# A change to a kernel

A Trainium2 kernel in raw Bass. Each change is traced through the code before it is run; then its result is given, and at the end why.

## The inputs

From the reference program:

~~~python
kernel_name = 'mk_rec_standalone_d1_rec_r8_67ad18'
~~~

The reference program's inputs, by name, type and shape:

~~~text
r_coords: float32 [2048, 10, 2]
r_region_idx: int32 [2048, 10]
r_poi_idx: int32 [2048, 10]
r_car_idx: int32 [2048]
r_week_idx: int32 [2048]
r_time_idx: int32 [2048]
L0_rec_region_tbl: float32 [1250, 8]
L0_rec_poi_tbl: float32 [64, 4]
L0_rec_car_tbl: float32 [62500, 16]
L0_rec_week_tbl: float32 [7, 3]
L0_rec_time_tbl: float32 [1440, 8]
L0_rec_W_rp: float32 [12, 32]
L0_rec_b_rp: float32 [32]
L0_rec_W_co: float32 [2, 8]
L0_rec_b_co: float32 [8]
L0_rec_conv_w: float32 [3, 40, 32]
L0_rec_conv_b: float32 [32]
L0_rec_Wih0: float32 [1024, 59]
L0_rec_Whh0: float32 [1024, 256]
L0_rec_bih0: float32 [1024]
L0_rec_bhh0: float32 [1024]
L0_rec_Wih1: float32 [1024, 256]
L0_rec_Whh1: float32 [1024, 256]
L0_rec_bih1: float32 [1024]
L0_rec_bhh1: float32 [1024]
L0_rec_W1: float32 [256, 512]
L0_rec_b1: float32 [512]
L0_rec_W2: float32 [512, 1024]
L0_rec_b2: float32 [1024]
L0_rec_W3: float32 [1024, 512]
L0_rec_b3: float32 [512]
~~~

## The kernel

This version passes the check below. Parts that the changes do not touch are left out, as marked.

~~~python
from contextlib import ExitStack
import concourse.bass as bass
from concourse import mybir
F32 = mybir.dt.float32
F32R = mybir.dt.float32r
F16 = mybir.dt.float16
BF16 = mybir.dt.bfloat16
I32 = mybir.dt.int32
ALU = mybir.AluOpType
ACT = mybir.ActivationFunctionType
AX = mybir.AxisListType
P = 128
# ... lines 13 to 16 left out
DMA = 16
# ... lines 18 to 30 left out
class Cell:
    def __init__(self, layer, t, counts, bank0, before, slots=None, first=False, last=False, batch=None,
# ... lines 33 to 41 left out
        self.tile, self.half, self.rec, self.split = counts
        self.bank0 = bank0
        self.before = before
# ... lines 45 to 64 left out
    return Cell(layer, t, base.counts(layer, t), bank0, before, first=(t == 0), last=(layer == 1 and t == last_t),
                batch=base.batch, x_part=x_part)
# ... lines 67 to 79 left out
def stages(eng, nbatch, steps):
# ... lines 81 to 85 left out
    def body(n, following):
# ... lines 87 to 91 left out
        with eng.Fori(0, steps - 6) as u:
            t = snap(u + 4)
            even, odd = snap(t % 2), snap((u + 1) % 2)
            tile, half = snap(base.tiles + u * 8 + 22), snap(base.halves + u * 2 + 6)
            rec = snap(base.recs + u * 2 + 4)
            yield "cell", Cell(0, t, (tile + 8, half + 2, rec + 2, half + 2), bank, (1, tile), slots=(odd, even),
                               batch=n, x_part=2)
            yield "cell", Cell(1, None, (tile, half, rec, rec + 2), bank, (0, tile + 16), slots=(even, odd))
# ... lines 100 to 111 left out
        before = (0, base.tiles + tiles)
# ... lines 113 to 139 left out
def build(nc, d):
    B, T, _ = d["r_coords"].shape
    REG, D_REG = d["region_tbl"].shape
    POI, D_POI = d["poi_tbl"].shape
# ... lines 144 to 156 left out
    K1, K2, O = D1 // P, D2 // P, D3 // P
    STEPS = T - TAPS + 1
    NB = B // NCOL
    GR = NCOL // P
# ... lines 161 to 170 left out
    assert K1 == 4 and K2 == 8 and O == 4
    assert NCOL // SIDES * T == POI_PIECES * NCOL
    BIASES = 4 * M + K2
    with ExitStack() as ctx:
        def sb(name, shape, dt, stack=ctx):
            return stack.enter_context(nc.sbuf_tensor(name, shape, dt))
        def sem(name):
            return ctx.enter_context(nc.semaphore(name))
# ... lines 179 to 210 left out
        b12 = sb("b12", [P, K2], F32)
        head_sum = sb("head_sum", [P, D3], F32)
        one_col = sb("one_col", [P, 1], F32)
        b2_col = sb("b2_col", [P, K2], F32)
# ... lines 215 to 260 left out
        with ExitStack() as before_layer1:
            w_nat.extend(sb(f"w_nat{i}", [P, M, H], F32, before_layer1) for i in (1, 2))
            w12_t = sb("w12_t", [P, K2, H + 1], F32, before_layer1)
        layer_buffers(1)
        with ExitStack() as before_head:
            w3 = sb("w3", [P, K2, D3], F32, before_head)
# ... lines 267 to 276 left out
        proj_in, conv_w_in = sem("proj_in"), sem("conv_w_in")
        week_tbl_in, b1_in = sem("week_tbl_in"), sem("b1_in")
        w1_in, w2_in, w3_in, b3_in = (sem("w1_in"), [sem(f"w2_in{i}") for i in range(W2_PARTS)], sem("w3_in"),
                                       sem("b3_in"))
        rows_first_in = [sem("rows_even_in"), sem("rows_odd_in")]
        rows_in = [sem("rows0_in"), sem("rows1_in")]
        emb_rows_in = sem("emb_rows_in")
        zeroed, proj_zeroed, proj_t_zeroed, block_zeroed = (sem("zeroed"), sem("proj_zeroed"), sem("proj_t_zeroed"),
                                                           sem("block_zeroed"))
        small_zeroed, small_step, small_ready = sem("small_zeroed"), sem("small_step"), sem("small_ready")
        small_turned, small_put = sem("small_turned"), sem("small_put")
        ident_zero, ident_ready = sem("ident_zero"), sem("ident_ready")
        idx_step, idx_ready = sem("idx_step"), sem("idx_ready")
        number_ready, week_number_ready = sem("number_ready"), sem("week_number_ready")
        week_step, week_put, week_copied = sem("week_step"), sem("week_put"), sem("week_copied")
        poi_step, poi_hot_put, poi_acc = sem("poi_step"), sem("poi_hot_put"), sem("poi_acc")
        poi_row_put, poi_spread_step, poi_spread_ready = sem("poi_row_put"), sem("poi_spread_step"), sem("poi_spread_ready")
        poi_spread_acc = sem("poi_spread_acc")
        poi_part_step, poi_part_put, poi_block_put = sem("poi_part_step"), sem("poi_part_put"), sem("poi_block_put")
        poi_sum_step, poi_put = sem("poi_sum_step"), sem("poi_put")
        coords_put = sem("coords_put")
        prep, row_max_done = sem("prep"), sem("row_max_done")
        bias_step, b2_put, bias_ready = sem("bias_step"), sem("b2_put"), sem("bias_ready")
        w_scaled, wx_scaled = [sem(f"w_scaled{i}") for i in range(3)], sem("wx_scaled")
        wh_acc, wh_hi_put, wh_lo_put = sem("wh_acc"), sem("wh_hi_put"), sem("wh_lo_put")
        wx_copied = sem("wx_copied")
        wx_acc, wx_hi_put, wx_lo_put = sem("wx_acc"), sem("wx_hi_put"), sem("wx_lo_put")
        emb_copied = sem("emb_copied")
        proj_turned, proj_put = sem("proj_turned"), sem("proj_put")
        band_acc, band_put = sem("band_acc"), sem("band_put")
        conv_bias_acc, conv_bias_put = sem("conv_bias_acc"), sem("conv_bias_put")
        w1_turned, w1_put, b1_turned = sem("w1_turned"), sem("w1_put"), sem("b1_turned")
# ... lines 309 to 315 stand in the diff
        first_turned, first_turned_put = sem("first_turned"), sem("first_turned_put")
        turned, turned_put = [sem("turned0"), sem("turned1")], [sem("turned0_put"), sem("turned1_put")]
        emb_turned, emb_act, emb_step, emb_ready = sem("emb_turned"), sem("emb_act"), sem("emb_step"), sem("emb_ready")
        emb_gates_acc, emb_gates_put = sem("emb_gates_acc"), sem("emb_gates_put")
        emb_gates_f_put = sem("emb_gates_f_put")
        conv_acc = sem("conv_acc")
        relu_done, neg_done, tanh_done = sem("relu_done"), sem("neg_done"), sem("tanh_done")
        elu_step, conv_hi_put, conv_lo_put = sem("elu_step"), sem("conv_hi_put"), sem("conv_lo_put")
        x_put = [sem("x0_put"), sem("x1_put"), sem("x2_put")]
        x_second_put = sem("x_second_put")
        def both(name):
            return [sem(f"{name}{layer}") for layer in range(2)]
        gate_acc, gate_act = both("gate_acc"), both("gate_act")
        gate_sum = sem("gate_sum")
        ig_done, fc_done, c_done, tanh_c_done = both("ig_done"), both("fc_done"), both("c_done"), both("tanh_c_done")
        h_full_done, h_hi_done, h_done = both("h_full_done"), both("h_hi_done"), both("h_done")
        last_step = sem("last_step")
        y_acc, y_put, y_free, y_out = sem("y_acc"), sem("y_put"), sem("y_free"), sem("y_out")
        ahead = 2
        OPENING_TILES = 6
        OWN_STEPS = (WIN, T - WIN)
        tables = {"region": d["region_tbl"], "poi": d["poi_tbl"], "car": d["car_tbl"], "time": d["time_tbl"]}
        EMB_PARTS = [[(j, g, i) for i, g in enumerate((GATE_I, GATE_G, GATE_O))] for j in range(HK)]
        EMB_PARTS.append([(j, GATE_F, 2 * j) for j in range(HK)])
        EMB_BEFORE = (0, 3, 6)
        EMB_FIRST = [(j, g, (0, 2, 3)[i % 3]) for i, (j, g, _) in enumerate(sum(EMB_PARTS, []))]
        EMB_BY_DVE = EMB_BEFORE[-1]
        QUARTERS = [(k, q) for k in range(HK) for q in range(2)]
        WX_BANKS = (0, 1, 3, 2)
        SPREAD_BANKS = (0, 1, 3, 2, 0)
        ACC, AUX = ([bank[:, b, :] for b in range(4)] for bank in (acc, aux))
        WH_BANKS = ((AUX[0], AUX[1], ACC[3], AUX[0]), (AUX[2], AUX[0], AUX[3], ACC[3]),
# ... lines 348 to 374 left out
        def put_pair(eng, s):
            for k in range(PAIR):
                put = x_put[1] if s else (x_put[0], x_second_put)[k]
                for part, made, places in ((conv_hi, conv_hi_put, (0, 2)), (conv_lo, conv_lo_put, (1,))):
                    eng.wait_ge(made, s + 1)
                    for half in range(2):
                        row = (half * PAIR + k) * D_CONV
                        for q in places:
                            eng.dma_start(x_in[q * Q:(q + 1) * Q, s * PAIR + k, half * HALF:(half + 1) * HALF]
# ... lines 384 to 387 left out
        def _(sp):
            def load(out, src, loaded):
                sp.dma_start(out, src, allow_slow_non_contiguous=True).then_inc(loaded, DMA)
            def rows_of(k, begin, end):
                return d[k].rearrange("(g p) t -> p g t", p=P)[:, begin:end, :]
# ... lines 393 to 428 left out
            load(w3[:, :, :], d["W3"].rearrange("(k p) n -> p k n", p=P), w3_in)
# ... lines 430 to 458 left out
        def _(pool):
# ... lines 460 to 468 left out
                               channel_multiplier=1, allow_small_or_imprecise_dtypes=True).then_inc(number_ready, 1)
            pool.wait_ge(number_ready, SIDES)
            nc.gpsimd.memset(poi_spread_f[:, :, :], 0.0).then_inc(poi_spread_step, 1)
            for side in range(SIDES):
                half = poi_spread_f[:, :, side * POI:(side + 1) * POI]
                pool.wait_ge(poi_spread_step, side + 1)
                nc.gpsimd.affine_select(out=half, in_=half, compare_op=ALU.not_equal, fill=1.0,
                                        base=-side * POI_PIECES, pattern=[[-1, POI_PIECES], [0, POI]],
                                        channel_multiplier=1).then_inc(poi_spread_step, 1)
            pool.wait_ge(poi_spread_step, 1 + SIDES)
            nc.gpsimd.tensor_copy(poi_spread[:, :, :], poi_spread_f[:, :, :]).then_inc(poi_spread_ready, 1)
            nc.gpsimd.iota(week_number[:, :], pattern=[[1, WEEK]], base=0, channel_multiplier=0,
                           allow_small_or_imprecise_dtypes=True).then_inc(week_number_ready, 1)
            nc.gpsimd.memset(proj_t[:, :], 0.0).then_inc(proj_t_zeroed, 1)
            nc.gpsimd.memset(poi_block[:, :, :, :], 0.0).then_inc(block_zeroed, 1)
            nc.gpsimd.memset(wx_rep[:, :, 3:7, D_EMB:Q], 0.0).then_inc(wx_copied, 1)
            nc.gpsimd.memset(emb[:, :, 0, D_EMB:Q], 0.0).then_inc(zeroed, 1)
            pool.wait_ge(zeroed, 1)
            def pace(n, cells):
                base = Base(n - 1, STEPS, plain)
                for layer, t in cells:
                    begin, tiles = (base.tile(t), 8) if t < STEPS else (Base(n, STEPS, plain).tile(t - STEPS),
                                                                        6 if t == STEPS else 8)
                    for k in range(tiles):
                        yield layer, begin + k + 1
            def week_lookup():
                rows = [P, NB * GR, D_WEEK, WEEK]
                pool.wait_ge(week_step, 1)
                pool.wait_ge(week_tbl_in, DMA)
                nc.gpsimd.tensor_tensor(week_part[:, :, :, :], week_hot[:, :, :].unsqueeze(2).to_broadcast(rows),
                                        week_tbl[:, :, :].rearrange("p w d -> p d w").unsqueeze(1).to_broadcast(rows),
# ... lines 500 to 505 stand in the diff
                                            ).then_inc(week_step if day + 1 < WEEK else week_put, 1)
            def poi_parts():
                pool.wait_ge(poi_tbl_in, SIDES * DMA)
                rest = poi_tbl
                for k in range(3):
                    nc.gpsimd.tensor_copy(poi_part[:, k, :], rest[:, :] if k == 0 else poi_rest[:, k - 1, :]
                                          ).then_inc(poi_part_put, 1)
                    if k < 2:
                        pool.wait_ge(poi_part_put, k + 1)
# ... lines 515 to 533 stand in the diff
                    if tiles is not None:
                        at = next(tiles, None)
                        if at is not None:
                            pool.wait_ge(gate_acc[at[0]], at[1])
                def gather(k, out, rows, landed):
                    wait_tile()
                    pool.indirect_dma_start(out, None, tables[k], bass.IndirectOffsetOnAxis(ap=rows, axis=0)
                                            ).then_inc(landed, DMA)
                def gather_steps(begin, end, poi, landed):
                    for t in range(begin, end):
                        for g in range(GR):
                            gather("region", feat[:, g, t, 0:D_REG], idx["region"][:, n * GR + g, t:t + 1], landed)
                            if poi:
                                gather("poi", feat[:, g, t, D_REG:D_REG + D_POI],
                                       idx["poi"][:, n * GR + g, t:t + 1], landed)
                def copy_coords():
                    nc.gpsimd.tensor_copy(feat[:, :, :, D_REG + D_POI:D_FEAT],
                                          coords[:, n * GR:(n + 1) * GR, :].rearrange("p g (t c) -> p g t c", c=2)
                                          ).then_inc(coords_put, 1)
                def gather_emb(begin, end):
                    for g in range(begin, end):
                        for k, at, cols in (("car", CAR_AT, slice(0, D_CAR)),
                                            ("time", TIME_AT, slice(D_CAR + D_WEEK, D_EMB))):
                            at += n * GR + g
                            gather(k, emb[:, g, 0, cols], small_idx[:, at:at + 1], emb_rows_in)
                def copy_emb():
                    pool.wait_ge(week_put, 1)
                    nc.gpsimd.tensor_copy(emb[:, :, 0, D_CAR:D_CAR + D_WEEK], week_rows[:, n * GR:(n + 1) * GR, :]
                                          ).then_inc(week_copied, 1)
                    pool.wait_ge(week_copied, n + 1)
                    pool.wait_ge(emb_rows_in, (n + 1) * (2 * GR * DMA))
                    nc.gpsimd.tensor_copy(emb[:, :, 1:4, :],
                                          emb[:, :, 0, :].unsqueeze(2).to_broadcast([P, GR, 3, Q])
                                          ).then_inc(emb_copied, 1)
                if n == 0:
                    pool.wait_ge(idx_ready, 1)
# ... lines 570 to 591 stand in the diff
                    if n == 1:
                        pool.wait_ge(later_coords_in, DMA)
                    copy_coords()
                    pool.wait_ge(emb_turned, n)
                    if n == 1:
                        pool.wait_ge(idx_ready, 3)
                    begun = list(pace(n, [(0, 3), (1, 2), (0, 4), (1, 3), (0, 5), (1, 4)]))
                    rows = GR * (2 + 2 * WIN)
                    tiles = (begun[i * len(begun) // rows] for i in range(rows))
                    gather_emb(0, GR)
                    gather_steps(0, WIN, True, rows_in[0])
                    tiles = None
                    copy_emb()
                    tiles = pace(n, [(1, 5), (0, 7), (1, 6), (0, 8)])
                    gather_steps(WIN, T, True, rows_in[1])
        @block.scalar
        def _(act):
            def load(out, src, loaded):
                act.dma_start(out, src, allow_slow_non_contiguous=True).then_inc(loaded, DMA)
            nc.scalar.preload_act_table(ACT.Sigmoid)
            load(idx_raw["region"][:, 0:GR, :], d["r_region_idx"].rearrange("(g p) t -> p g t", p=P)[:, 0:GR, :],
                 first_idx_in)
            load(b1_nat[:, :], d["b1"].rearrange("(k p) -> k p", p=P), b1_in)
            act.wait_ge(small_zeroed, 1)
            for k, at in (("car", CAR_AT), ("time", TIME_AT), ("week", DAY_AT)):
                load(small_raw[at:at + NB * GR, :], d[f"r_{k}_idx"].rearrange("(g p) -> g p", p=P), small_idx_in)
            load(poi_flat[:, :], d["r_poi_idx"][0:NCOL, :].rearrange("b t -> (b t)").rearrange("(r n) -> r n", n=NCOL),
                 poi_flat_in)
            for side in range(SIDES):
                load(poi_tbl[side * POI:(side + 1) * POI, :], d["poi_tbl"], poi_tbl_in)
            def put_proj():
                act.wait_ge(proj_turned, 1)
# ... lines 624 to 627 left out
            def scale_rows(i, begin=0, end=M):
                layer = 0 if i == 0 else 1
                act.wait_ge(prep, (4, 9)[layer])
                for m in range(begin, end):
# ... lines 632 to 643 left out
            def put_wh_hi(i, begin=0, end=len(QUARTERS)):
                for a in range(begin, end):
# ... lines 646 to 655 left out
            def put_head_hi(a):
                act.wait_ge(head_acc, a + 1)
# ... lines 658 to 684 left out
            def cell_acts(s):
                layer = s.layer
                for j in range(HK):
                    if layer == 1:
                        act.wait_ge(h_done[1], ahead + s.half + j - 1)
# ... lines 690 to 702 left out
                    act.wait_ge(c_done[layer], s.half + j + 1)
                    nc.scalar.activation(tanh_c[layer][:, j, :], cell_c[layer][:, j, :], ACT.Tanh
                                         ).then_inc(tanh_c_done[layer], 1)
            def final_acts(s):
                for p, (j, cols) in enumerate(FINAL_PARTS):
                    act.wait_ge(h_done[1], ahead + s.half + j - 1)
                    for i, g in enumerate(s.gates):
                        if g == GATE_O:
                            act.wait_ge(c_done[1], s.half + p + 1)
# ... lines 712 to 732 left out
            for m in range(6, K2):
# ... lines 734 to 780 left out
        def _(dve):
# ... lines 782 to 792 left out
            def indices(i, k, rows, groups, loaded):
                dve.wait_ge(*loaded)
                raw, wrap = idx_raw[k][:, groups, :], idx_wrap[:, groups, :]
                nc.vector.tensor_scalar(wrap, raw, 0.0, float(rows), ALU.is_lt, ALU.mult).then_inc(idx_step, 1)
                dve.wait_ge(idx_step, 2 * i + 1)
                nc.vector.tensor_tensor(wrap, wrap, raw, ALU.add).then_inc(idx_step, 1)
# ... lines 799 to 801 left out
            def small_indices():
                dve.wait_ge(small_idx_in, 3 * DMA)
                dve.wait_ge(small_step, 6)
                nc.vector.tensor_scalar(small_wrap[:, :], small_raw[:, :], 0.0, small_rows[:, 0:1], ALU.is_lt, ALU.mult
                                        ).then_inc(small_step, 1)
                dve.wait_ge(small_step, 7)
                nc.vector.tensor_tensor(small_wrap[:, :], small_wrap[:, :], small_raw[:, :], ALU.add
# ... lines 809 to 826 left out
            def row_scales(layer):
# ... lines 828 to 840 left out
                nc.vector.tensor_scalar(row_scale[:, layer, :].bitcast(I32), bits, -1.0, float(SCALE_FROM),
                                        ALU.mult, ALU.add).then_inc(prep, 1)
                nc.vector.tensor_scalar(unscale[:, layer, :].bitcast(I32), bits, float(-UNSCALE_BY), None,
                                        ALU.add).then_inc(prep, 1)
                dve.wait_ge(prep, steps + 4)
            def scale_wx():
                dve.wait_ge(wx_in, DMA)
                nc.vector.tensor_tensor(wx_nat[:, :, 0:D_X], wx_nat[:, :, 0:D_X],
                                        row_scale[:, 0, :].unsqueeze(2).to_broadcast([P, M, D_X]), ALU.mult
                                        ).then_inc(wx_scaled, 1)
            def put_wh_lo(i, begin=0, end=len(QUARTERS)):
                for a in range(begin, end):
                    k, q = QUARTERS[a]
                    cols = slice(q * NCOL, (q + 1) * NCOL)
                    dve.wait_ge(wh_hi_put, 4 * i + a + 1)
                    nc.vector.tensor_tensor(wh[:, i, LO, k, cols], WH_BANKS[i][a], wh[:, i, HI, k, cols],
                                            ALU.subtract).then_inc(wh_lo_put, 1)
            def put_wx_lo():
                for b in range(4):
                    out, rows = (wx, 3 * Q) if b < 2 else (we, 4 * Q)
                    cols = slice(b % 2 * NCOL, (b % 2 + 1) * NCOL)
                    dve.wait_ge(wx_hi_put, b + 1)
                    nc.vector.tensor_tensor(out[2 * Q:rows, cols], aux[2 * Q:rows, WX_BANKS[b], :],
                                            out[2 * Q:rows, cols].bitcast(F32), ALU.subtract).then_inc(wx_lo_put, 1)
            def put_band():
                dve.wait_ge(band_acc, 1)
                nc.vector.tensor_copy(conv_band[:, :], aux[0:KF, 0, 0:P]).then_inc(band_put, 1)
            def put_conv_bias():
                dve.wait_ge(conv_bias_acc, 1)
                nc.vector.tensor_copy(conv_bias[:, :], aux[:, 1, P:P + 1]).then_inc(conv_bias_put, 1)
                dve.wait_ge(conv_bias_put, 1)
                nc.vector.tensor_scalar(conv_bias_neg[:, :], conv_bias[:, :], -1.0, None, ALU.mult
                                        ).then_inc(conv_bias_put, 1)
            def add_biases():
                dve.wait_ge(bias_turned, 1)
                bias = acc[:, 2, 0:4 * M].rearrange("p (l i m) -> p l i m", l=2, i=2)
                nc.vector.tensor_copy(gate_bias[:, :, :], bias[:, :, 0, :]).then_inc(bias_step, 1)
                nc.vector.tensor_copy(b2_col[:, :], acc[:, 2, 4 * M:BIASES]).then_inc(b2_put, 1)
                dve.wait_ge(bias_step, 1)
                nc.vector.tensor_tensor(gate_bias[:, :, :], gate_bias[:, :, :], bias[:, :, 1, :], ALU.add
                                        ).then_inc(bias_ready, 1)
            def add_head_bias():
# ... lines 883 to 888 stand in the diff
                                        ALU.subtract).then_inc(head_low_put, 1)
            def put_w1():
                dve.wait_ge(w1_turned, 2)
                nc.vector.tensor_copy(w1_t[:, 2:4, 0:H], acc[:, 1, :].rearrange("p (k a) -> p k a", k=2)
                                      ).then_inc(w1_put, 1)
            def poi_indices():
                dve.wait_ge(poi_flat_in, DMA)
                nc.vector.tensor_scalar(poi_wrap[:, :], poi_flat[:, :], 0.0, float(POI), ALU.is_lt, ALU.mult
                                        ).then_inc(poi_step, 1)
                dve.wait_ge(poi_step, 1)
                nc.vector.tensor_tensor(poi_wrap[:, :], poi_wrap[:, :], poi_flat[:, :], ALU.add).then_inc(poi_step, 1)
                dve.wait_ge(poi_step, 2)
                nc.vector.tensor_scalar(poi_row[:, :], poi_wrap[:, :], 0.0, float(POI - 1), ALU.max, ALU.min
                                        ).then_inc(poi_row_put, 1)
            def poi_one_hot(begin, end):
                dve.wait_ge(number_ready, SIDES)
                columns = poi_hot[:, :, :].rearrange("p b t -> p (b t)")
                for i in range(begin, end):
                    dve.wait_ge(poi_spread_acc, i + 1)
                    nc.vector.tensor_scalar(columns[:, i * NCOL:(i + 1) * NCOL], spread_bank(i), poi_number[:, 0:1], None,
                                            ALU.is_equal).then_inc(poi_hot_put, 1)
            def put_poi_block():
                dve.wait_ge(block_zeroed, 1)
                dve.wait_ge(poi_part_put, 3)
                for side in range(SIDES):
                    rows = slice(side * POI, (side + 1) * POI)
                    nc.vector.tensor_copy(poi_block[rows, side, :, :], poi_part[rows, :, :]).then_inc(poi_block_put, 1)
            def put_poi():
                dve.wait_ge(poi_acc, 1)
                rows = aux[:, 2, 0:GR * T * 3 * D_POI].rearrange("p (r s q f) -> p r s q f", s=SIDES, q=3, f=D_POI)
                nc.vector.tensor_copy(poi_sum[:, :, :, :], rows[:, :, :, 2, :]).then_inc(poi_sum_step, 1)
                dve.wait_ge(poi_sum_step, 1)
                nc.vector.tensor_tensor(poi_sum[:, :, :, :], poi_sum[:, :, :, :], rows[:, :, :, 1, :], ALU.add
# ... lines 922 to 924 left out
                for side in range(SIDES):
                    nc.vector.tensor_tensor(feat[:, side * groups:(side + 1) * groups, :, D_REG:D_REG + D_POI],
                                            poi_sum[:, :, side, :].rearrange("p (g t) f -> p g t f", g=groups),
                                            rows[:, :, side, 0, :].rearrange("p (g t) f -> p g t f", g=groups),
                                            ALU.add).then_inc(poi_put, 1)
            def elu(chunk, cols, out, free):
                dve.wait_ge(tanh_done, chunk + 1)
                nc.vector.tensor_scalar(neg_part[:, cols], tanh_part[:, cols], -1.0, 1.0, ALU.mult, ALU.add
# ... lines 933 to 936 left out
                nc.vector.scalar_tensor_tensor(neg_part[:, cols], tanh_part[:, cols], 2.0, neg_part[:, cols],
                                               ALU.mult, ALU.mult).then_inc(elu_step, 1)
                dve.wait_ge(elu_step, chunk * 4 + 3)
                dve.wait_ge(relu_done, chunk + 1)
                nc.vector.tensor_tensor(relu_part[:, cols], relu_part[:, cols], neg_part[:, cols], ALU.add
# ... lines 942 to 957 left out
            def add_embeddings(s, j, g):
                dve.wait_ge(gate_acc[0], s.tile + s.place(j, g) + 1)
                nc.vector.tensor_tensor(gates[0][:, j, g, :], acc[:, s.bank(j, g), :], emb_gates[:, g * HK + j, :],
                                        ALU.add).then_inc(gate_sum, 1)
# ... lines 962 to 965 left out
            def update_c(s, layer, j):
# ... lines 967 to 975 left out
                if s.first:
                    nc.vector.tensor_tensor(c, i_gate, g_gate, ALU.mult).then_inc(c_done[layer], 1)
                else:
                    nc.vector.tensor_tensor(ig[:, j, :], i_gate, g_gate, ALU.mult).then_inc(ig_done[layer], 1)
                if not s.first:
# ... lines 981 to 983 left out
                    nc.vector.tensor_tensor(c, f_gate, c, ALU.mult).then_inc(fc_done[layer], 1)
                    dve.wait_ge(ig_done[layer], s.rec + (j + 1))
                    dve.wait_ge(fc_done[layer], s.rec + (j + 1))
                    nc.vector.tensor_tensor(c, c, ig[:, j, :], ALU.add).then_inc(c_done[layer], 1)
            def update_h(s, layer, j):
# ... lines 989 to 991 left out
                dve.wait_ge(tanh_c_done[layer], s.half + (j + 1))
                if s.last:
                    last = s.batch * HK + j
                    nc.vector.tensor_tensor(h_full[:, j, :], o_gate, th, ALU.mult).then_inc(last_step, 1)
# ... lines 996 to 1003 left out
                nc.vector.tensor_tensor(h_full[:, j, :], o_gate, th, ALU.mult).then_inc(h_full_done[layer], 1)
                nc.vector.tensor_tensor(hi, o_gate, th, ALU.mult).then_inc(h_hi_done[layer], 1)
# ... lines 1006 to 1008 left out
            def copy_emb_gates(begin, end):
                for i in range(begin, end):
# ... lines 1011 to 1036 left out
            def add_y(n, begin, end):
                if begin == 0:
                    dve.wait_ge(y_free, n + 1)
                for g in range(begin, end):
                    dve.wait_ge(y_acc, n * GR + g + 1)
                    nc.vector.tensor_tensor(y[:, g, :], aux[:, g, :], b_head[:, :], ALU.add).then_inc(y_put, 1)
            def final_cell(s):
                for p, (j, cols) in enumerate(FINAL_PARTS):
# ... lines 1045 to 1049 left out
                    nc.vector.tensor_tensor(ig[:, j, cols], i_gate, g_gate, ALU.mult).then_inc(ig_done[1], 1)
# ... lines 1051 to 1053 left out
                    nc.vector.tensor_tensor(c, f_gate, c, ALU.mult).then_inc(fc_done[1], 1)
                    dve.wait_ge(ig_done[1], s.rec + (p + 1))
                    dve.wait_ge(fc_done[1], s.rec + (p + 1))
                    nc.vector.tensor_tensor(c, c, ig[:, j, cols], ALU.add).then_inc(c_done[1], 1)
                    dve.wait_ge(gate_act[1], acts + 4)
                    dve.wait_ge(tanh_c_done[1], s.half + (p + 1))
                    hi = h_last[:, HI, j, cols]
                    nc.vector.tensor_tensor(hi, o_gate, th, ALU.mult).then_inc(last_step, 1)
                    nc.vector.tensor_tensor(h_full[:, j, cols], o_gate, th, ALU.mult).then_inc(last_step, 1)
                    dve.wait_ge(last_step, FINAL_LAST + p * 2 + 2)
                    nc.vector.tensor_tensor(h_last[:, LO, j, cols], h_full[:, j, cols], hi.bitcast(F32), ALU.subtract
                                            ).then_inc(h_done[1], 1)
            indices(0, "region", REG, slice(0, GR), (first_idx_in, DMA))
            put_w1()
            small_indices()
            poi_indices()
            row_maxima(0)
            row_scales(0)
            put_small()
            scale_wx()
            week_one_hot()
            poi_one_hot(0, 3)
            put_poi_block()
            poi_one_hot(3, POI_PIECES)
            row_maxima(1)
            put_poi()
            put_band()
            put_conv_bias()
            row_maxima(2)
            put_wx_lo()
            row_scales(1)
            put_wh_lo(0)
            add_biases()
            elu(0, slice(0, HALF), (0, slice(0, HALF)), ())
# ... lines 1088 to 1093 stand in the diff
            update_c(first, 0, 1)
            copy_emb_gates(2, 4)
# ... lines 1096 to 1102 stand in the diff
            cell(second)
            put_wh_lo(2)
            dve.wait_ge(x_second_put, HALVES_DMAS * DMA)
            later = slice(GR, NB * GR)
# ... lines 1107 to 1112 stand in the diff
            cell(fifth)
            dve.wait_ge(head_bias_acc, 1)
            dve.wait_ge(b3_in, DMA)
            nc.vector.tensor_tensor(b_head[:, :], aux[:, 0, :], b3_row[:, :], ALU.add).then_inc(head_bias_put, 1)
            for stage in stages(dve, NB, STEPS):
                kind = stage[0]
                if kind == "turn_emb":
                    split_emb(stage[1])
                elif kind == "conv":
                    n, c = stage[1:]
                    if c == 0:
                        free = [(i, x_count(i, n - 1)) for i in (0, 1)]
                    else:
                        free = []
                    elu(chunk_of(n, c), slice(0, NCOL), (c, slice(0, NCOL)), free)
                elif kind == "cell":
                    final_cell(stage[1]) if stage[1].final else cell(stage[1])
                elif kind == "head":
                    n = stage[1]
                    add_y(n, 0 if not isinstance(n, int) else GR // 2, GR)
        @block.tensor
        def _(pe):
            def product_w12(m):
                pe.wait_ge(w2_in[m * W2_PARTS // K2], DMA)
                if m >= 4:
                    pe.wait_ge(w12_put, m - 3)
                for k in range(K1):
                    mm = nc.tensor.matmul(acc[:, (m + 2) % 4, 0:H + 1], w2[:, k, m * P:(m + 1) * P], w1_t[:, k, :],
                                          start=(k == 0), stop=(k == K1 - 1))
                mm.then_inc(w12_acc, 1)
            def turn_wh(i, free, begin=0):
                for a, ready in enumerate(free, begin):
# ... lines 1145 to 1185 left out
                nc.tensor.matmul(aux[:, 1, P:P + 1], conv_w[:, :, :].rearrange("k s o -> k (s o)"), proj_bias[:, :],
                                 start=True, stop=True).then_inc(conv_bias_acc, 1)
            def spread_poi(begin, end):
                pe.wait_ge(poi_spread_ready, 1)
                pe.wait_ge(poi_row_put, 1)
                for i in range(begin, end):
                    if i == 3:
                        pe.wait_ge(small_put, 1)
                    elif i == 4:
                        pe.wait_ge(poi_hot_put, 1)
                    nc.tensor.matmul(spread_bank(i), poi_spread[:, i, :], poi_row[:, :], start=True, stop=True
                                     ).then_inc(poi_spread_acc, 1)
            def poi_rows():
                pe.wait_ge(poi_block_put, SIDES)
                pe.wait_ge(poi_hot_put, POI_PIECES)
                width = SIDES * 3 * D_POI
                for g in range(GR // SIDES):
                    for t in range(T):
                        at = (g * T + t) * width
                        mm = nc.tensor.matmul(aux[:, 2, at:at + width], poi_hot[:, g * P:(g + 1) * P, t],
                                              poi_block[:, :, :, :].rearrange("k s q f -> k (s q f)"),
                                              start=True, stop=True)
                mm.then_inc(poi_acc, 1)
            def product_head(a, begin=0, end=K2):
                pe.wait_ge(w3_in, DMA)
                if begin == 0:
                    pe.wait_ge(wh_lo_put, 2) if a == 0 else pe.wait_ge(head_low_put, 1)
                pe.wait_ge(w12_put, K2)
                for k in range(begin, end):
                    mm = nc.tensor.matmul(head_bank, w12_t[:, k, a * P:(a + 1) * P], w3[:, k, :],
                                          start=(k == 0), stop=(k == K2 - 1))
                if end == K2:
# ... lines 1218 to 1224 stand in the diff
                for g in range(GR):
                    mm = nc.tensor.transpose(out[0:steps * D_FEAT, g * P:(g + 1) * P],
                                             feat[:, g, begin:begin + steps, :].rearrange("p t f -> p (t f)"),
                                             ident[:, :])
                mm.then_inc(done, 1)
            def turn_emb(out):
                for g in range(GR):
                    mm = nc.tensor.transpose(out[:, g * P:(g + 1) * P],
                                             emb[:, g, :, :].rearrange("p q f -> p (q f)"), ident[:, :])
                mm.then_inc(emb_turned, 1)
            def conv_pair(s):
                for half in range(2):
                    mm = nc.tensor.matmul(aux[half * 2 * D_CONV:(half + 1) * 2 * D_CONV, 3, 0:HALF],
                                          conv_band[0:KP, 0:2 * D_CONV], feat_t[0:KP, s, half * HALF:(half + 1) * HALF],
                                          start=True, stop=True)
                mm.then_inc(conv_acc, 1)
            def conv_chunk(c):
                nc.tensor.matmul(aux[:, 3, :], conv_band[:, :], feat_t[:, c, :], start=True, stop=True
                                 ).then_inc(conv_acc, 1)
            def emb_product(n, part):
                for j, g, bank in EMB_PARTS[part]:
                    m = g * HK + j
                    nc.tensor.matmul(aux[:, bank, :], we[:, m * P:(m + 1) * P], emb_in[:, :],
                                     start=True, stop=True).then_inc(emb_gates_acc, 1)
            def emb_products_first(begin, end):
                for i in range(begin, end):
                    j, g, bank = EMB_FIRST[i]
                    pe.wait_ge(*((wh_lo_put, (6, 5, 7)[i]) if i < 3 else (emb_gates_put, i - 2)))
                    m = g * HK + j
                    nc.tensor.matmul(aux[:, bank, :], we[:, m * P:(m + 1) * P], emb_in[:, :],
                                     start=True, stop=True).then_inc(emb_gates_acc, 1)
            def cell(s):
# ... lines 1257 to 1262 left out
                for j in range(HK):
                    for g in s.gates:
# ... lines 1265 to 1278 left out
                        else:
                            for c in range(HK):
                                if opens:
                                    pe.wait_ge(h_done[0], s.half + (c + 1))
# ... lines 1283 to 1287 left out
                        if not s.first:
                            for c in range(HK):
                                if opens:
                                    pe.wait_ge(h_done[layer], s.half + (c - 1 + (ahead if layer == 1 else 0)))
# ... lines 1292 to 1318 left out
            def final_cell(s):
# ... lines 1320 to 1324 left out
                def inputs(place):
# ... lines 1326 to 1331 left out
                    for c in range(HK):
                        if place == 0:
                            pe.wait_ge(h_done[0], s.half + (c + 1))
# ... lines 1335 to 1337 left out
                def recurrent(place):
                    bank, cols, rows = at(place)
                    for c in range(HK):
                        if place == 0:
                            pe.wait_ge(h_done[1], s.half + (c - 1 + ahead))
# ... lines 1343 to 1408 left out
            for m in range(6, K2):
# ... lines 1410 to 1413 left out
            for even_odd in range(2):
                pe.wait_ge(rows_first_in[even_odd], 2 * GR * DMA)
            pe.wait_ge(poi_put, SIDES)
            pe.wait_ge(coords_first_put, 1)
            pe.wait_ge(w12_put, K2)
            turn_steps(acc[:, 1, :], 0, PAIR_WIN, first_turned)
            turn_wh(0, [(wh_lo_put, 1)], begin=3)
# ... lines 1421 to 1424 left out
            product_head(0, 0, K2 // 2)
            turn_wh(1, [(wx_lo_put, 4), (wh_lo_put, 4), (relu_done, 1), (wh_lo_put, 3)])
            product_head(0, K2 // 2, K2 - 2)
            pe.wait_ge(emb_copied, 1)
            turn_emb(acc[:, 0, :])
            product_head(0, K2 - 2, K2)
# ... lines 1431 to 1444 left out
            product_head(1, 4, K2)
# ... lines 1446 to 1460 left out
            sum_head_bias()
# ... lines 1462 to 1518 left out
~~~

## The check

Each version is built for the chip and then run in the instruction-level simulator with its race detector on. The run must end, and the outputs must be finite and agree with the reference within bounds. A version can fail by a data race, a semaphore race, a deadlock, NaN or inf, wrong values, a read of memory that it has not written, or a refusal by the build. The simulator fills memory that was never written with NaN and refuses most reads of bytes that still belong to an earlier tile.

## Change 1, to the kernel above

~~~diff
--- before.py
+++ after.py
@@ -309,7 +309,6 @@
         w12_acc, w12_put = sem("w12_acc"), sem("w12_put")
         head_acc, head_hi_put, head_low_put = sem("head_acc"), sem("head_hi_put"), sem("head_low_put")
         b12_ready = sem("b12_ready")
-        head_sum_scaled = sem("head_sum_scaled")
         one_ready, head_sum_step, head_bias_acc, head_bias_put = (sem("one_ready"), sem("head_sum_step"),
                                                                   sem("head_bias_acc"), sem("head_bias_put"))
         coords_first_put = sem("coords_first_put")
@@ -500,6 +499,7 @@
                                         ALU.mult).then_inc(week_step, 1)
                 pool.wait_ge(week_step, 2)
                 nc.gpsimd.tensor_copy(week_rows[:, :, :], week_part[:, :, :, 0]).then_inc(week_step, 1)
+            def sum_week():
                 for day in range(1, WEEK):
                     pool.wait_ge(week_step, day + 2)
                     nc.gpsimd.tensor_tensor(week_rows[:, :, :], week_rows[:, :, :], week_part[:, :, :, day], ALU.add
@@ -515,19 +515,6 @@
                         nc.gpsimd.tensor_tensor(poi_rest[:, k, :], rest[:, :] if k == 0 else poi_rest[:, k - 1, :],
                                                 poi_part[:, k, :], ALU.subtract).then_inc(poi_part_step, 1)
                         pool.wait_ge(poi_part_step, k + 1)
-            def sum_head_bias():
-                pool.wait_ge(head_acc, 2)
-                pool.wait_ge(b12_ready, 1)
-                for k in range(K2):
-                    nc.gpsimd.tensor_scalar(w3[:, k, :], w3[:, k, :], b12[:, k:k + 1], None, ALU.mult
-                                            ).then_inc(head_sum_scaled, 1)
-                pool.wait_ge(head_sum_scaled, 2)
-                nc.gpsimd.tensor_tensor(head_sum[:, :], w3[:, 0, :], w3[:, 1, :], ALU.add).then_inc(head_sum_step, 1)
-                for k in range(2, K2):
-                    pool.wait_ge(head_sum_scaled, k + 1)
-                    pool.wait_ge(head_sum_step, k - 1)
-                    nc.gpsimd.tensor_tensor(head_sum[:, :], head_sum[:, :], w3[:, k, :], ALU.add
-                                            ).then_inc(head_sum_step, 1)
             for n in range(NB):
                 tiles = None
                 def wait_tile():
@@ -570,22 +557,22 @@
                     gather_steps(0, 1, False, rows_first_in[0])
                     poi_parts()
                     gather_steps(1, 2, False, rows_first_in[1])
+                    week_lookup()
                     pool.wait_ge(rows_first_in[0], GR * DMA)
                     pool.wait_ge(w12_put, 4)
                     gather_steps(2, 3, False, rows_first_in[0])
-                    week_lookup()
+                    sum_week()
                     pool.wait_ge(rows_first_in[1], GR * DMA)
                     gather_steps(3, 4, False, rows_first_in[1])
-                    pool.wait_ge(rows_first_in[0], 2 * GR * DMA)
-                    gather_emb(0, 2)
-                    pool.wait_ge(rows_first_in[1], 2 * GR * DMA)
-                    gather_emb(2, GR)
+                    gather_emb(0, 1)
+                    for half in range(2):
+                        pool.wait_ge(rows_first_in[half], 2 * GR * DMA)
+                    gather_emb(1, GR)
                     copy_emb()
                     for t in range(PAIR_WIN, T):
                         landed = rows_in[0 if t < WIN else 1]
                         gather_steps(t, t + 1, False, landed)
                         pool.wait_ge(landed, (t - (PAIR_WIN if t < WIN else WIN) + 1) * GR * DMA)
-                    sum_head_bias()
                 else:
                     for c in range(CH):
                         pool.wait_ge(turned[c], n)
@@ -883,6 +870,17 @@
                 dve.wait_ge(w12_put, K2)
                 dve.wait_ge(b2_put, 1)
                 nc.vector.tensor_tensor(b12[:, :], w12_t[:, :, H], b2_col[:, :], ALU.add).then_inc(b12_ready, 1)
+            def sum_head_bias(begin, end):
+                for k in range(begin, end):
+                    if k == 0:
+                        dve.wait_ge(w3_in, DMA)
+                        dve.wait_ge(b12_ready, 1)
+                        nc.vector.tensor_scalar(head_sum[:, :], w3[:, 0, :], b12[:, 0:1], None, ALU.mult
+                                                ).then_inc(head_sum_step, 1)
+                    else:
+                        dve.wait_ge(head_sum_step, k)
+                        nc.vector.scalar_tensor_tensor(head_sum[:, :], w3[:, k, :], b12[:, k:k + 1], head_sum[:, :],
+                                                       ALU.mult, ALU.add).then_inc(head_sum_step, 1)
             def put_head_lo(a):
                 dve.wait_ge(head_hi_put, a + 1)
                 nc.vector.tensor_tensor(w_head[:, LO, a, :], head_bank, w_head[:, HI, a, :].bitcast(F32),
@@ -1088,6 +1086,8 @@
             put_wh_lo(1)
             split_emb(0)
             put_head_lo(0)
+            add_head_bias()
+            sum_head_bias(0, 1)
             first, second, third, fourth, fifth = opening_cells(STEPS)
             update_c(first, 0, 0)
             copy_emb_gates(0, 2)
@@ -1096,7 +1096,7 @@
             update_h(first, 0, 0)
             copy_emb_gates(4, EMB_BY_DVE)
             update_h(first, 0, 1)
-            add_head_bias()
+            sum_head_bias(1, 5)
             put_head_lo(1)
             elu(1, slice(0, HALF), (0, slice(HALF, NCOL)), ())
             dve.wait_ge(emb_gates_f_put, M - EMB_BY_DVE)
@@ -1107,6 +1107,7 @@
             indices(1, "region", REG, later, (later_idx_in, 2 * DMA))
             cell(third)
             cell(fourth)
+            sum_head_bias(5, K2)
             dve.wait_ge(idx_ready, 2)
             indices(2, "poi", POI, later, (later_idx_in, 2 * DMA))
             elu(chunk_of(0, 1), slice(0, NCOL), (1, slice(0, NCOL)), [])
@@ -1218,7 +1219,7 @@
                     mm.then_inc(head_acc, 1)
             def sum_head_bias():
                 pe.wait_ge(one_ready, 1)
-                pe.wait_ge(head_sum_step, K2 - 1)
+                pe.wait_ge(head_sum_step, K2)
                 nc.tensor.matmul(aux[:, 0, :], one_col[:, 0:1].to_broadcast([P, P]), head_sum[:, :], start=True,
                                  stop=True).then_inc(head_bias_acc, 1)
             def turn_steps(out, begin, steps, done):
~~~

### Trace

1. Hunks in diff order.
 - Semaphore `head_sum_scaled` is deleted.
 - Pool `week_lookup` is cut after the copy that seeds `week_rows`. The six adds become `sum_week`, using `week_step`, `week_put`, `week_part` and `week_rows`.
 - Pool `sum_head_bias` is deleted, with its waits on `head_acc` 2 and `b12_ready` 1 and its in-place writes of `w3`.
 - Pool opening order: `week_lookup` moves before the `rows_first_in[0]` and `w12_put` 4 waits. `sum_week` takes its old place. `gather_emb` becomes (0, 1), two waits, (1, GR). The final call goes.
 - DVE gains `sum_head_bias(begin, end)`: `w3`, `b12`, `head_sum`, `head_sum_step`.
 - DVE calls `add_head_bias()` and `sum_head_bias(0, 1)` after `put_head_lo(0)`, (1, 5) in the old place of `add_head_bias()`, and (5, K2) after `cell(fourth)`.
 - PE waits `head_sum_step` K2 rather than K2 - 1.

2. Does the head sum count agree? K2 = 8. At k=0 DVE waits `w3_in` 16 and `b12_ready` 1, writes `head_sum` = w3[0]*b12[0], and the count becomes 1. At k=1 `dve.wait_ge(head_sum_step, k)` waits 1 and the count becomes 2. At k=4 it waits 4 and makes 5, which ends part (1, 5). At k=5 it waits 5, and at k=7 it waits 7 and makes 8. PE waits 8. The old chain made 1 + 6 = 7 = K2 - 1, because it began with an add of two products; the new one has eight instructions. Every increment comes from DVE and each is preceded by a wait on its predecessor, so no other increment can meet these waits.

3. Are the same-engine dependences on DVE covered? The Trainium skill (VectorE page) warns that DRAIN does not make a same-engine read-after-write safe, and that a stale per-partition scalar is the typical case. `b12` is written by `add_head_bias` with `.then_inc(b12_ready, 1)`, and k=0 waits `b12_ready` before reading `b12[:, 0:1]`. Later k read the same finished write. `head_sum` is read and rewritten in place by `scalar_tensor_tensor` at identical addresses, one behind the other's semaphore. Closed for both buffers.

4. Are the new operands legal? `w3[:, k, :]` is [P, D3] F32 in SBUF and `head_sum` is [P, D3] F32. `b12[:, k:k + 1]` is an F32 [P, 1] pointer scalar. All start at partition 0, so the different-quadrant hang does not arise. The result is head_sum = w3[k]*b12[k] + head_sum, the same sum of eight products as before. The operation order (ALU.mult with the scalar, then ALU.add with in1) gives this.

5. Who fills `w3`, and who else touches it? SP loads it with `w3_in`. DVE waits `w3_in` DMA, the full 16. PE `product_head` reads `w3` for both halves. The old Pool code overwrote `w3`, which is why it waited `head_acc` 2. The new code only reads it, so `product_head(1, ...)` may overlap with DVE without conflict. Dropping the `head_acc` wait is right for this reason.

6. Can the earlier `add_head_bias` stall for ever? It waits `w12_put` 8 and `b2_put` 1. `put_head_lo(0)` precedes it and depends on `head_acc` 1 through `head_hi_put`. `product_head` itself waits `pe.wait_ge(w12_put, K2)` and `w3_in`. So `w12_put` 8 and `w3_in` have arrived by then. `b2_put` comes from `add_biases`, earlier on DVE. No cycle.

7. Memory reused after scopes: `w12_t` lies in `before_layer1`, whose space `layer_buffers(1)` reuses. `add_head_bias` now reads column H earlier, before any DVE cell of layer 1, so that hazard only narrows. `w3` lies in `before_head`. Its DVE reads end at k=7, before `head_sum_step` 8 and hence before `head_bias_acc`. Could some writer of reused space have relied on Pool's order after its sum? Pool's printed later writes go to `feat` and `emb`, already written in batch 0 while `w3` was live, so they cannot share its bytes. Allocations in lines 267 to 276 are left out. DVE writers there after `cell(fifth)` follow the wait on `head_bias_acc`.

8. Could PE and DVE deadlock around the PE sum? PE now needs DVE to pass `cell(third)` and `cell(fourth)` before `head_sum_step` reaches 8. DVE needs `head_bias_acc` only after `cell(fifth)`. If PE placed its sum before its own third or fourth cell, a cycle would form. The printed PE order gives `product_head(1, 4, K2)`, then lines 1446 to 1460, then `sum_head_bias()`. Those fifteen lines are left out and have room for the second to fourth cells, but they do not show them. DVE parts 0 to 4 run well before. The cycle is unproved and remains the chief uncertainty. The bank written, `aux[:, 0, :]`, and the DVE reader behind `head_bias_acc` are unchanged; only the time at which PE may reach it changes. In the passing code the sum's readiness came from Pool, with no tie to the DVE cells, so aux 0 use had to be protected by PE-side order and waits already.

9. Does the week split keep its counts? DVE makes `week_step` 1 in `week_one_hot`. Pool waits 1, its product makes 2, it waits 2, and the copy makes 3. In `sum_week` day 1 waits 3 and makes 4; day 3 waits 5 and makes 6; day 6 waits 8 and increments `week_put`. Between the halves stand only region gathers into `feat`, touching neither week buffer. `copy_emb` waits `week_put` 1. Counts close.

10. Does moving `week_lookup` ahead create a cycle? Pool now waits `week_step` 1 before the gathers of step 2. DVE ahead of `week_one_hot` runs indices, `put_w1`, small and POI indices, maxima, scales, `put_small` and `scale_wx`. Their printed waits are on loads and similar early work, none on the step 2 gathers. `poi_parts`, which DVE needs for `put_poi_block`, still stands before. The two waits crossed cover `rows_first_in[0]` and `w12_put` 4, and the old code needed both anyway. No printed line makes either a condition for the week buffers.

11. Does `gather_emb(0, 1)` still have its indices? It reads `small_idx` with no direct wait. `put_small` precedes `week_one_hot` on DVE, and Pool passes `week_step` 1 in `week_lookup`, still before `gather_emb`. The internals of `put_small` are left out, but the ordering relation is the same one. The destination `emb[:, g, 0, cols]` avoids the zeroed columns D_EMB:Q and the week columns, and no batch 0 reader precedes it.

12. Landing counts: `gather_emb` issues 2 for g=0 and 6 for g=1..3, eight in all with GR = 4. `copy_emb` waits `(n + 1) * (2 * GR * DMA)` = 128, the total. `rows_first_in` is waited at the full 128 for each half. At the first emb gathers up to 4 + 4 + 2 = 10 indirect DMAs are in flight, against 8 before. Batch 1 issues long runs of gathers with no landing wait between them, so 10 is not a new kind of load. The GR waits on each half still precede the second increments to that half, so partial counts cannot mix.

13. Deleted Pool waits: did `head_acc` 2 or `b12_ready` protect batch 1? Before `copy_coords` Pool waits `turned[c]` n for each chunk, before the emb gathers `emb_turned` n, and for indices `idx_ready` 3. These cover the PE readers of `feat` and `emb` directly. No printed line still names `head_sum_scaled`.

14. Weighing: counts, RAW waits, legality and landings all close. The riskiest new access is the in-place DVE accumulation of `head_sum` with pointer scalar `b12`, closed by `dve.wait_ge(head_sum_step, k)` and `dve.wait_ge(b12_ready, 1)`. The remaining risk is the hidden place of the PE sum relative to the fourth cell, which would be a deadlock. The forecast is a pass.

Verdict before the run: it passes the check (chance of passing: 83 in 100).

### Result

The version passed the check.

## Why change 1 passed

A near version failed with a semaphore race:

~~~text
SemaphoreRace: Pool (I-369) waits for semaphore $128 emb_rows_in >= 32, which can be met by Pool (I-349) (incremented it to 16), Pool (I-352) (incremented it to 32) and also by Pool (I-363) (incremented it to 80), Pool (I-366) (incremented it to 96): on hardware the wait may pass after either.
~~~

From that version to this one (the hunks that bear on the fault; 8 others are left out):

~~~diff
--- before.py
+++ after.py
@@ -582,7 +568,5 @@
                     for half in range(2):
                         pool.wait_ge(rows_first_in[half], 2 * GR * DMA)
-                    gather_emb(1, 3)
-                    pool.wait_ge(emb_rows_in, 2 * DMA)
-                    gather_emb(3, GR)
+                    gather_emb(1, GR)
                     copy_emb()
                     for t in range(PAIR_WIN, T):
~~~

It holds because the only wait on `emb_rows_in` in batch 0 is the full total. `gather_emb(0, 1)` issues 2 gathers and `gather_emb(1, GR)` issues 6, so 8 × 16 = 128, and `copy_emb` waits `(n + 1) * (2 * GR * DMA)` = 128. Nothing short of all eight landings meets it.

The near version split the second call into `gather_emb(1, 3)`, `pool.wait_ge(emb_rows_in, 2 * DMA)` and `gather_emb(3, GR)`. Six gathers, worth 96, were then in flight at a wait for 32. The message names I-369 waiting for 32, with I-349 and I-352 as the first two increments and I-363 (to 80) and I-366 (to 96) as others that can meet it. Those last two are likely the gathers of g=2.

The rule comes from the message and from the Trainium skill's DMA page: two in-flight DMAs sharing a semaphore can fill each other's count, and landings are not ordered by issue. `rows_first_in` keeps to the rule, because each half is waited at `GR * DMA` before its second four gathers are issued.

The new DVE sum is ordered by `dve.wait_ge(b12_ready, 1)` and `dve.wait_ge(head_sum_step, k)`, and PE waits all K2 = 8 increments.

On a chip. No chip run of this version is shown, and a pass in the simulator leaves that open.

The trace in hindsight. The forecast was right. Step 12 decided it: 2 + 6 gathers against a wait of 128, and each half's first wait before its second increments. Step 14 ranks the DVE accumulation above this place, where the near version broke.

Step 8 is false where it says the old sum's readiness came "from Pool, with no tie to the DVE cells". The old Pool code waited `b12_ready`, which the old DVE order raised only after `update_h(first, 0, 1)`, so it was tied to the first cell.

Step 8's deadlock doubt rested on left-out PE lines; the pass settles it for the simulator. Step 7's claim about DVE writers over reused `w3` space rests on left-out allocations. Step 8's protection of `aux[:, 0, :]` is inferred. Steps 10 and 11 partly rest on the unseen insides of `put_small`.

To carry over. When DMA issues are regrouped around waits on a shared semaphore, add up every increment that can be in flight at each wait. Accept the wait only if its value needs all of them, or if each one that it does not need is ordered after those that it counts.
